# A change to a kernel

A Trainium2 kernel in raw Bass. Each change is traced through the code before it is run; then its result is given, and at the end why.

## The inputs

The reference program's inputs, by name, type and shape:

~~~text
L0_attn_x: float32 [2, 2048, 256]
L0_attn_Wq: float32 [256, 256]
L0_attn_bq: float32 [256]
L0_attn_Wk: float32 [256, 256]
L0_attn_bk: float32 [256]
L0_attn_Wv: float32 [256, 256]
L0_attn_bv: float32 [256]
L0_attn_Wo: float32 [256, 256]
L0_attn_bo: float32 [256]
L0_ffn_gamma_x: float32 [256]
L0_ffn_gamma_slot: float32 [256]
L0_ffn_slot_embeds: float32 [8, 128, 256]
L0_ffn_w1: float32 [256, 1024]
L0_ffn_w2: float32 [1024, 256]
L0_c: float32 [2, 256]
L0_wmod: float32 [256, 1536]
L1_attn_ln_gamma: float32 [256]
L1_attn_ln_beta: float32 [256]
L1_attn_W_in: float32 [256, 1160]
L1_attn_b_in: float32 [1160]
L1_attn_A_log: float32 [8]
L1_attn_D_skip: float32 [8]
L1_attn_dt_bias: float32 [8]
L1_attn_W_out: float32 [512, 256]
L1_attn_b_out: float32 [256]
L1_ffn_gate_w: float32 [16, 256]
L1_ffn_Wg: float32 [16, 512, 256]
L1_ffn_Wu: float32 [16, 512, 256]
L1_ffn_Wd: float32 [16, 256, 512]
L1_ffn_Ws_g: float32 [512, 256]
L1_ffn_Ws_u: float32 [512, 256]
L1_ffn_Ws_d: float32 [256, 512]
L1_c: float32 [2, 256]
L1_wmod: float32 [256, 1536]
~~~

## The kernel

This version passes the check below. Parts that the changes do not touch are left out, as marked.

~~~python
import concourse.bass as bass
from concourse import mybir
from contextlib import ExitStack
F32 = mybir.dt.float32
BF16 = mybir.dt.bfloat16
I32 = mybir.dt.int32
ALU = mybir.AluOpType
FR = mybir.dt.float32r
ACT = mybir.ActivationFunctionType
AX = mybir.AxisListType.X
P = 128
B, T, C = 2, 2048, 256
CH = C // P
NTB = T // P
# ... lines 15 to 20 left out
WINDOW = 16
# ... lines 22 to 26 left out
USED = []
def setup(nc, ctx):
    def sb(name, shape, dt=F32):
        return ctx.enter_context(nc.sbuf_tensor(name, shape, dt))
    def ps(name, shape, dt=F32):
        return ctx.enter_context(nc.psum_tensor(name, shape, dt))
    def sem(name):
# ... lines 34 to 43 stand in the diff
    nc.tensor.matmul(out, ah, bh, start=start, stop=False)
    nc.tensor.matmul(out, al, bh, start=False, stop=False)
    return nc.tensor.matmul(out, ah, bl, start=False, stop=stop)
# ... lines 47 to 56 left out
def finish_stats(nc, chain, powed, m, n0, n1, eps=LN_EPS):
# ... lines 58 to 70 left out
    def gpsimd():
        pool.wait_ge(chain, 7)
        pool.tensor_tensor(rstd, rstd, m.neghalf[:, n0:n1], ALU.pow).then_inc(powed, 1)
    return vector, gpsimd
def attention(nc, m, w):
    scale = float(C) ** -0.5
    with ExitStack() as ctx:
        sb, ps, sem = setup(nc, ctx)
# ... lines 79 to 139 left out
        block = ctx.enter_context(nc.Block())
# ... lines 141 to 223 left out
        gate = {0: None, 1: 0, 2: 1}
# ... lines 225 to 227 left out
        def _(sp):
            chunk = lambda v, c: v[:, c * 512:(c + 1) * 512].rearrange("(h p) n -> p h n", p=P)
            xt = w["x"].rearrange("(t p) c -> p t c", p=P)
            sp.dma_start(cc[:], w["c_cols"].rearrange("l p h b -> p l h b")).then_inc(s["c_in"], 16)
            sp.dma_start(wm[0][0], chunk(w["wmod0"], 0)).then_inc(wm_in[0][0], 16)
            sp.dma_start(m.x[:, tile(0):tile(0) + GT, :], xt[:, tile(0):tile(0) + GT, :]).then_inc(x_in[0], 16)
            sp.dma_start(wm[0][1], chunk(w["wmod0"], 1)).then_inc(wm_in[0][1], 16)
            sp.dma_start(m.x[:, tile(1):tile(1) + GT, :], xt[:, tile(1):tile(1) + GT, :]).then_inc(x_in[1], 16)
            sp.dma_start(wm[0][2], chunk(w["wmod0"], 2)).then_inc(wm_in[0][2], 16)
            for c in range(NMOD // 2):
                sp.dma_start(wm[1][c], chunk(w["wmod1"], c)).then_inc(wm_in[1][c], 16)
            for p in range(2, NGR):
                sp.dma_start(m.x[:, tile(p):tile(p) + GT, :], xt[:, tile(p):tile(p) + GT, :]).then_inc(x_in[p], 16)
            sp.dma_start(m.se, w["slot_embeds"].rearrange("(t p) c -> p t c", p=P)).then_inc(s["slots_in"], 16)
            sp.dma_start(gamma[:], w["gamma_slot"].partition_broadcast(P)).then_inc(s["slots_in"], 16)
            sp.wait_ge(s["lo_done"], at["m", len(MODS) - 1, 0] + 1)
            for k in range(NMOD):
                sp.dma_start(m.mod_dram[1][:, k, :], rows[k]).then_inc(s["stored"], 16)
            sp.wait_ge(s["stored"], 16 * NMOD)
            sp.wait_ge(s["gated"], B)
            sp.wait_ge(s["gated_rows"], B)
            sp.dma_start(gx, w["gamma_x"].partition_broadcast(P)).then_inc(s["gx_in"], 16)
            sp.wait_ge(s["x_done"], NT - NTB // 2)
            sp.dma_start(m.x_dram[:, NTB // 2:NTB, :], m.x[:, NT - NTB // 2:NT, :]).then_inc(s["stored"], 16)
            sp.wait_ge(s["stored"], 16 * NMOD + 16)
            sp.wait_ge(s["x_done"], NT)
        @block.gpsimd
        def _(pool):
# ... lines 256 to 259 left out
            nc.gpsimd.affine_select(out=m.ident[:], in_=m.ident[:], compare_op=ALU.not_equal, fill=1.0,
                                    base=0, pattern=[[-1, P]], channel_multiplier=1).then_inc(s["shaped"], 1)
            pool.wait_ge(s["shaped"], 1)
            nc.gpsimd.tensor_copy(m.identb[:], m.ident[:])
            nc.gpsimd.affine_select(out=m.mask[:], in_=m.mask[:], compare_op=ALU.is_ge, fill=NEG,
                                    base=WINDOW - P, pattern=[[1, 2 * P]], channel_multiplier=-1).then_inc(s["shaped"], 1)
# ... lines 266 to 268 left out
                nc.gpsimd.tensor_tensor(m.rstd[:, group], m.rstd[:, group], m.neghalf[:, group], ALU.pow).then_inc(s["powed"], 1)
# ... lines 270 to 305 left out
        def _(pe):
# ... lines 307 to 345 left out
            def turn(job):
                _, p, o = job
# ... lines 348 to 354 left out
            def turn_embeddings(job):
                _, k, half = job
# ... lines 357 to 361 left out
            def query(job):
                _, p, o = job
# ... lines 364 to 369 left out
            def value(job):
                _, p, o = job
# ... lines 372 to 403 left out
            def transposes(job):
                _, n, g = job
# ... lines 406 to 410 left out
            def weighted(job):
                _, n, g = job
# ... lines 413 to 440 left out
        def _(act):
# ... lines 442 to 537 left out
        def _(dve):
# ... lines 539 to 624 left out
            def update(n):
                b, it = ROWS[n]
                t, two = b * NTB + it, slice(n % 2, n % 2 + 1)
                dve.wait_ge(s["exp_done"], n + 1)
                nc.vector.reciprocal(rden[:, two], esum[:, two]).then_inc(s["rden_done"], 1)
                dve.wait_ge(s["rden_done"], n + 1)
                dve.wait_ge(s["rowed"], (own_q(n)[0] + 1) * GT)
                dve.wait_ge(s["pv_done"], probs_to[n + 1])
                nc.vector.scalar_tensor_tensor(out=m.x[:, t, :], in0=pO[:], scalar=rden[:, two], in1=m.x[:, t, :],
                                               op0=ALU.mult, op1=ALU.add).then_inc(s["x_done"], 1)
# ... lines 635 to 639 left out
            def stats(p):
# ... lines 641 to 751 left out
STATE, HEADS = 64, 8
INNER = 2 * C
# ... lines 754 to 760 left out
def soft_mixture(nc, m, w):
    with ExitStack() as ctx:
        sb, ps, sem = setup(nc, ctx)
        KB = 1024
# ... lines 765 to 804 left out
        m.cs = placed("cs", [P, NT, 4, HEADS], kept + 2 * W_BYTES)
        m.upto, cumT, m.after, m.ones = [placed(n, [P, P], kept + 22 * KB + k * KB // 2) for k, n in enumerate(("upto", "cumT", "after", "ones"))]
# ... lines 807 to 815 left out
        f_e, f_u, f_d, f_z, f_l, f_dA, f_cum = [placed("f_" + n, [P, P], area + (20 + 10 * (k // 4)) * KB + k % 4 * KB // 2)
# ... lines 817 to 824 left out
        PAIRS = NTB // 2
# ... lines 826 to 830 left out
        m.last_rows = [uh_[1][:, q % 2] for q in range(PAIRS - 2, PAIRS)]
# ... lines 832 to 844 left out
        names = ("stat_chain stat_powed centred normed squared clamped powed xn_done xT_ready xT_high xT_low "
                 "l_ready part_done max_done nmax_done exp_done raw_done top_done t_ready t_copied_a t_copied_d sl_ready rsum_done sl_scaled e_high "
                 "h_ready h_done y_ready y_done ones_done mt_ready rmax_done tops_kept tops_in shifted p_done o_ready "
                 "crs_done x_done w_in x_out x_back st_done small_in mods_in u_bias u_chain u_pow "
                 "u_cent u_h u_st u_mv u_var u_pow2 u_nb u_un u_add u_gate u_x u_last "
# ... lines 850 to 856 stand in the diff
        NH = NTB // 2
        parts = [("w1", 0), ("w1", 1), ("slots", 0), ("w2", 0), ("w2", 1)] + [("hid", n) for n in range(3)] + [("slots", 1)]
        parts += [("hid", n) for n in range(3, SH * HT)]
# ... lines 860 to 862 left out
        def staged(b, g):
            return (pT[:], upper_half)[g % 2] if b else (pT[:], pO[:], upper_half, pT[:])[g]
# ... lines 865 to 883 left out
        DECAYS = [(0, NTB, (0, "dt", PAIRS - 1, 0)), (NTB, NTB + m.decayed, (1, "dt", m.decayed // 2 - 1, 0))]
        dt_, wdt_, ecum_, cums_ = [m.cs[:, :, k, :] for k in range(4)]
        def decay_cols(k):
            a, z, _ = DECAYS[k]
# ... lines 888 to 903 left out
        def _(sp):
# ... lines 905 to 955 left out
            sp.wait_ge(s["y_ready"], B * E)
# ... lines 957 to 959 left out
            def decay_rows(k):
                sp.wait_ge(s["f_cumT"], k + 1)
                a, z, _ = DECAYS[k]
                sp.dma_start(m.cum_dram[a * HEADS:z * HEADS, :], cumT[0:(z - a) * HEADS, :]).then_inc(s["f_out"], 16)
            def first_stage():
                sp.wait_ge(s["o_ready"], B * NTB)
                sp.wait_ge(s["f_kept"], 1)
                sp.wait_ge(s["f_out"], 16)
                sp.wait_ge(s["f_turned"], 2)
                sp.dma_start(m.csb[:, 0], m.cs[:, 0]).then_inc(s["bb_in"], 16)
# ... lines 970 to 972 left out
            for q in range(PAIRS):
# ... lines 974 to 978 left out
                if q == 1:
                    sp.wait_ge(u_out[0], 16 * (PAIRS // 2 + 1))
# ... lines 981 to 984 left out
            sp.wait_ge(s["bb_in"], 48)
            sp.wait_ge(s["bias_in"], 32)
# ... lines 987 to 994 stand in the diff
                b, q = n // PAIRS, n % PAIRS
                tiles = slice(b * NTB + 2 * q, b * NTB + 2 * q + 2)
                pool.wait_ge(s["u_chain"], 7 * (n + 1))
                nc.gpsimd.tensor_tensor(m.rstd[:, tiles], m.rstd[:, tiles], m.neghalf[:, 0:2], ALU.pow).then_inc(s["u_pow"], 1)
            def state_rows(b):
                power(b * PAIRS)
                for q in range(PAIRS):
                    n = b * PAIRS + q
                    h, xq = rows_of(b, q), m.x[:, b * NTB + 2 * q:b * NTB + 2 * q + 2, :]
                    pool.wait_ge(s["u_var"], n + 1)
                    nc.gpsimd.tensor_tensor(urs[:, q % 2], urs[:, q % 2], m.neghalf[:, 0:2], ALU.pow).then_inc(s["u_pow2"], 1)
                    if q + 1 < PAIRS:
                        power(n + 1)
                    if b and q >= PAIRS - 3:
                        continue
                    pool.wait_ge(s["u_un"], n + 1)
                    nc.gpsimd.tensor_tensor(h, h, over(ubout[b][:], 2), ALU.add).then_inc(s["u_add"], 1)
                    pool.wait_ge(s["u_add"], n + 1)
# ... lines 1013 to 1018 stand in the diff
                    for g in range(NG):
                        pool.wait_ge(s["clamped"], g + 1)
                        nc.gpsimd.tensor_tensor(ss[:, g % 2], ss[:, g % 2], m.neghalf[:, 0:GT], ALU.pow).then_inc(s["powed"], 1)
                    state_rows(0)
                pool.wait_ge(s["h_ready"], (b + 1) * SH * HT)
                for a in range(SH):
                    nc.gpsimd.memset(sp_[a][:].rearrange("p (e c) -> p e c", c=PW)[:, :, C:PW], 1.0).then_inc(s["ones_done"], 1)
            pool.wait_ge(s["sl_ready"], B * E)
            for v in (m.upto, m.after, m.ones):
                nc.gpsimd.memset(v[:], 1.0).then_inc(s["ones_set"], 1)
            pool.wait_ge(s["ones_set"], 3)
            nc.gpsimd.affine_select(out=m.upto[:], in_=m.upto[:], compare_op=ALU.is_ge, fill=0.0,
                                    base=0, pattern=[[1, P]], channel_multiplier=-1).then_inc(s["shaped"], 1)
            nc.gpsimd.affine_select(out=m.after[:], in_=m.after[:], compare_op=ALU.is_gt, fill=0.0,
                                    base=0, pattern=[[-1, P]], channel_multiplier=1).then_inc(s["shaped"], 1)
            pool.wait_ge(s["y_ready"], B * E)
            state_rows(1)
        @block.vector
        def _(dve):
            def modulate(b, g):
                if g >= 2:
                    dve.wait_ge(s["xn_done"], XN_PARTS + (g - 1) * GT)
                else:
                    dve.wait_ge(s["y_ready"], b * E)
# ... lines 1043 to 1145 left out
            def update(b, t):
                n = b * NTB + t + 1
                r, xt = crs[:, t % 2:t % 2 + 1], m.x[:, b * NTB + t, :]
                dve.wait_ge(s["o_ready"], n)
                nc.vector.reciprocal(r, pO[:, t % 2, C:PW]).then_inc(s["crs_done"], 1)
                dve.wait_ge(s["crs_done"], n)
                nc.vector.scalar_tensor_tensor(out=xt, in0=pO[:, t % 2, 0:C], scalar=r, in1=xt,
                                               op0=ALU.mult, op1=ALU.add).then_inc(s["x_done"], 1)
                dve.wait_ge(s["x_done"], n)
                nc.vector.bn_stats(m.st[:, b * NTB + t, :], xt).then_inc(s["st_done"], 1)
# ... lines 1156 to 1227 left out
                nc.vector.tensor_scalar_add(u, e, 1.0).then_inc(s["f_u"], 1)
                dve.wait_ge(s["f_u"], k + 1)
                nc.vector.tensor_scalar_add(d, u, -1.0).then_inc(s["f_chain"], 1)
                dve.wait_ge(s["f_chain"], CHAIN * k + 1)
                nc.vector.tensor_scalar(z, d, 0.0, None, ALU.is_equal).then_inc(s["f_chain"], 1)
                dve.wait_ge(s["f_chain"], CHAIN * k + 2)
                nc.vector.tensor_tensor(d, d, z, ALU.add).then_inc(s["f_chain"], 1)
                dve.wait_ge(s["f_chain"], CHAIN * k + 3)
                nc.vector.reciprocal(d, d).then_inc(s["f_chain"], 1)
                nc.vector.tensor_tensor(z, z, e, ALU.mult).then_inc(s["f_chain"], 1)
                dve.wait_ge(s["f_chain"], CHAIN * k + 4)
                nc.vector.tensor_tensor(d, d, e, ALU.mult).then_inc(s["f_chain"], 1)
# ... lines 1240 to 1244 left out
                nc.vector.tensor_tensor(l, l, d, ALU.mult).then_inc(s["f_chain"], 1)
                dve.wait_ge(s["f_chain"], CHAIN * k + 7)
                dve.wait_ge(s["f_chain"], CHAIN * k + 5)
                nc.vector.tensor_tensor(l, l, z, ALU.add).then_inc(s["f_chain"], 1)
# ... lines 1249 to 1261 left out
                nc.vector.tensor_copy(f_cum[:, cols], decay_bank(k, 0)).then_inc(s["f_kept"], 1)
# ... lines 1263 to 1267 left out
                nc.vector.tensor_copy(cumT[0:rows, :], pL[0:rows, (2 + k) * GW:(2 + k) * GW + P]).then_inc(s["f_cumT"], 1)
# ... lines 1269 to 1430 left out
        def _(act):
# ... lines 1432 to 1615 left out
        def _(pe):
# ... lines 1617 to 1736 left out
                nc.tensor.matmul(decay_bank(k, 2)[0:STATE], m.ones[:, 0:STATE], dA, start=True, stop=True).then_inc(s["f_cum"], 1)
# ... lines 1738 to 1740 left out
                nc.tensor.transpose(pL[0:cols.stop, (2 + k) * GW:(2 + k) * GW + P], f_cum[:, cols], m.ident[:]).then_inc(s["f_turned"], 1)
# ... lines 1742 to 1845 left out
BITS = 30
RADIX = 16
HB = 4
KB = 1024
# ... lines 1850 to 1860 left out
def state_space(nc, m, w):
    with ExitStack() as ctx:
        sb, ps, sem = setup(nc, ctx)
        winh, winl, wogh, wogl, cumb = m.winh, m.winl, m.wogh, m.wogl, m.cumb
        uh, ul = m.uh, sb("g_ul", [P, B, CH, P], FR)
        cs, et = m.csb, m.etb
# ... lines 1867 to 1872 left out
        xs, dtx, xw, xD, zr, y = [wide6[:, k] for k in range(6)]
# ... lines 1874 to 1876 left out
        H = sb("g_H", [P, B, INNER])
        yh, yl = sb("g_yh", [P, INNER // P, P], FR), sb("g_yl", [P, INNER // P, P], FR)
        dskip = sb("g_dskip", [P, HEADS])
# ... lines 1880 to 1882 left out
        py, pi, pst, pyT = [ps("g_p" + n, [P, 512]) for n in ("y", "i", "st", "yT")]
# ... lines 1884 to 1886 left out
        NL = (NTB - m.decayed) * HEADS
        neg, cumT = sb("g_neg", [P, HEADS]), m.late_cumT
        f_e, f_u, f_d, f_z, f_l, f_dA, f_cum = [sb("g_f" + n, [P, NL]) for n in ("e", "u", "d", "z", "l", "dA", "cum")]
        by_head = lambda v: v[:].rearrange("p (t h) -> p t h", h=HEADS)
        dt_, wdt_, ecum_, cums_ = [m.cs[:, late, k, :] for k in range(4)]
        gw, minus_gw = sb("h_gw", [P, CH, EX]), sb("h_mgw", [P, CH, EX])
        mv, rs = sb("h_mv", [P, 2, 2]), sb("h_rs", [P, 2, 1])
        mn, sm, ex = sb("h_mn", [P, 2, 1]), sb("h_sm", [P, 2, 1]), sb("h_ex", [P, 2, EX])
# ... lines 1895 to 1911 stand in the diff
        NJ = NTB * B
        LAST = NJ + 8
        SPLITS = (25, 27, 29)
        PRIMED = 3
        tile = lambda n: n % B * NTB + n // B
# ... lines 1917 to 1928 stand in the diff
                if tile(n) == late.start:
                    sp.wait_ge(s["f_kept"], 1)
                    sp.wait_ge(s["f_out"], 16)
                if n >= B:
                    sp.wait_ge(s["dd_done"], (n - 1) * HEADS)
                    sp.wait_ge(s["t1_done"], n - 1)
                    sp.wait_ge(s["hs_done"], n - 1)
                    sp.wait_ge(s["xw_done"], n - 1)
                sp.dma_start(cs[:, b], m.cs[:, t]).then_inc(cs_in[b], 16)
                sp.dma_start(et[:, b], m.etot[:, t]).then_inc(cs_in[b], 16)
                sp.dma_start(cumb[:, b].rearrange("p h t -> p (h t)"),
                             m.cum_dram[t * HEADS:(t + 1) * HEADS, :].rearrange("h t -> (h t)").partition_broadcast(P)).then_inc(cs_in[b], 16)
            def rows(r):
                sp.wait_ge(s["sc_done"], r + 1)
                late_row = r >= NJ - HB
                sp.dma_start(m.y_dram[:, tile(r), :], m.x[:, tile(r), :]).then_inc(m.kept_late if late_row else kept_out[r // (NJ // 2)], 16)
                sp.dma_start(m.rows.rearrange("(t p) c -> p t c", p=P)[:, tile(r), :],
                             hx[:, r % HB]).then_inc(m.rows_late if late_row else rows_out[r % HB], 16)
# ... lines 1947 to 1949 left out
            sp.dma_start(gw[:], w["gate_wT"].rearrange("(h p) n -> p h n", p=P)).then_inc(s["gate_in"], 16)
# ... lines 1951 to 1955 left out
            sp.dma_start(m.mod[:, :, SB:GB + 1, :].rearrange("p b m c -> p b (m c)"),
                         m.mod_dram[1][:, SB:GB + 1, :].rearrange("b m c -> b (m c)").partition_broadcast(P)).then_inc(s["mods_in"], 16)
            stage(4)
            for dst, src in ((m.wg, w["Ws_gT"]), (m.wu, w["Ws_uT"]), (m.wd, w["Ws_dT"])):
                sp.dma_start(dst[:], src.rearrange("(h p) n -> p h n", p=P)).then_inc(s["shared_in"], 16)
            sp.wait_ge(s["f_cumT"], 1)
            sp.dma_start(m.cum_dram[late.start * HEADS:late.stop * HEADS, :], cumT[0:NL, :]).then_inc(s["f_out"], 16)
            for n in range(5, LAST):
# ... lines 1964 to 1967 left out
            sp.wait_ge(s["shared_in"], 48)
            for q in range(HB):
# ... lines 1970 to 2022 stand in the diff
                if n >= B:
                    act.wait_ge(s["ip_ready"], n - 2)
                    act.wait_ge(u_in[tile(n) * P // (T // 2)], 16)
                nc.scalar.copy(uh[:, n % B], turned(n)).then_inc(s["uh_done"], 1)
            def evacuate(n):
                b = n % B
                act.wait_ge(s["ip_ready"], n)
                act.wait_ge(s["st_ready"], max(n - 1, 0))
                nc.scalar.copy(bc[:, b, :, 0:STATE], pbc.rearrange("p (k n) -> p k n", k=2)).then_inc(s["bc_copied"], 1)
                act.wait_ge(s["xD_done"], max(n - 1, 0))
                for cols, src in px:
                    last = nc.scalar.copy(xs[:, b, cols], src)
                last.then_inc(s["xs_copied"], 1)
                act.wait_ge(s["yg_done"], max(n - 1, 0))
                nc.scalar.activation(zr[:, b], pz[:], ACT.Tanh, scale=0.5).then_inc(s["th_done"], 1)
                if is_job(n + 1):
                    act.wait_ge(s["xs_copied"], n + 1)
                    nc.scalar.copy(slabs[2], m.bias[:, 2 * SLAB:DT0]).then_inc(s["px_set"], 1)
            def gate_bias(n):
                act.wait_ge(s["zr_done"], n)
                act.wait_ge(s["xs_copied"], n)
                nc.scalar.copy(m.pL[:, P:P + 2 * SLAB], m.bias[:, 0:2 * SLAB]).then_inc(s["pz_set"], 1)
# ... lines 2045 to 2048 left out
            def by_state(n):
                act.wait_ge(s["bt_ready"], n + 1)
                act.wait_ge(s["i_ready"], max(n - 1, 0))
                nc.scalar.copy(bcT[:, n % B].rearrange("p a t -> p (a t)"), pbt[:, 0:2 * P]).then_inc(s["bt_copied"], 1)
# ... lines 2053 to 2099 left out
            def first_gelu(f):
# ... lines 2101 to 2103 left out
            def split_high(k):
# ... lines 2105 to 2148 left out
        def _(dve):
# ... lines 2150 to 2156 left out
            def gates(n):
                dve.wait_ge(s["th_done"], n + 1)
                nc.vector.scalar_tensor_tensor(out=zr[:, n % B], in0=zr[:, n % B], scalar=1.0, in1=pz[:],
                                               op0=ALU.add, op1=ALU.mult).then_inc(s["zr_done"], 1)
            def masked(n):
                dve.wait_ge(s["g_ready"], n + 1)
                nc.vector.tensor_tensor(gm[:, n % B], pbt[:, 2 * P:3 * P], m.upto[:], ALU.mult).then_inc(s["gm_done"], 1)
# ... lines 2164 to 2173 left out
                nc.vector.tensor_tensor(heads(y[:, b]), heads(pi[:]), wide(cs[:, b, 2]), ALU.mult).then_inc(s["t1_done"], 1)
# ... lines 2175 to 2180 left out
                    nc.vector.tensor_tensor(h, h, over(m.last_bout[:], 2), ALU.add).then_inc(s["last_rows"], 1)
                if part == 1:
                    dve.wait_ge(s["last_rows"], 3 * i + 1)
                    nc.vector.tensor_tensor(h, h, over(m.last_gate, 2), ALU.mult).then_inc(s["last_rows"], 1)
                if part == 2:
                    dve.wait_ge(s["last_rows"], 3 * i + 2)
                    nc.vector.tensor_tensor(xq, xq, h, ALU.add).then_inc(s["last_rows"], 1)
# ... lines 2188 to 2193 left out
            def update(n):
                b = n % B
                dve.wait_ge(s["hs_done"], n + 1)
                dve.wait_ge(s["st_ready"], n + 1)
                nc.vector.tensor_tensor(H[0:STATE, b], H[0:STATE, b], pst[0:STATE, :], ALU.add).then_inc(s["h_done"], 1)
# ... lines 2199 to 2202 left out
                nc.vector.tensor_tensor(y[:, b], py[:], y[:, b], ALU.add).then_inc(s["t2_done"], 1)
# ... lines 2204 to 2209 left out
                nc.vector.bn_stats(m.st[:, tile(n), :], xt).then_inc(s["stats"], 1)
# ... lines 2211 to 2213 left out
                nc.vector.bn_aggr(mv[:, r % 2], m.st[:, tile(r), :]).then_inc(s["mv_done"], 1)
                dve.wait_ge(s["mv_done"], r + 1)
                nc.vector.tensor_scalar(rs[:, r % 2], mv[:, r % 2, 1:2], LN_EPS, None, ALU.add).then_inc(s["ve_done"], 1)
# ... lines 2217 to 2230 left out
                nc.vector.tensor_reduce(mn[:, r % 2], pg, AX, ALU.min).then_inc(s["mn_done"], 1)
# ... lines 2232 to 2235 left out
                nc.vector.tensor_scalar(hx[:, r % HB, C:ROW], ex[:, r % 2], sm[:, r % 2], None, ALU.mult).then_inc(s["sc_done"], 1)
# ... lines 2237 to 2239 left out
                nc.vector.tensor_copy(m.sc[quarter, u % GT * P:(u % GT + 1) * P], pS[quarter, :]).then_inc(s["s_copied"], 1)
            def late_ratio():
                dve.wait_ge(s["f_exp"], 2)
                nc.vector.tensor_scalar_add(f_u[:], f_e[:], 1.0).then_inc(s["f_u"], 1)
                dve.wait_ge(s["f_u"], 1)
                nc.vector.tensor_scalar_add(f_d[:], f_u[:], -1.0).then_inc(s["f_chain"], 1)
                dve.wait_ge(s["f_chain"], 1)
                nc.vector.tensor_scalar(f_z[:], f_d[:], 0.0, None, ALU.is_equal).then_inc(s["f_chain"], 1)
                dve.wait_ge(s["f_chain"], 2)
                nc.vector.tensor_tensor(f_d[:], f_d[:], f_z[:], ALU.add).then_inc(s["f_chain"], 1)
                dve.wait_ge(s["f_chain"], 3)
                nc.vector.reciprocal(f_d[:], f_d[:]).then_inc(s["f_chain"], 1)
                nc.vector.tensor_tensor(f_z[:], f_z[:], f_e[:], ALU.mult).then_inc(s["f_chain"], 1)
                dve.wait_ge(s["f_chain"], 4)
                nc.vector.tensor_tensor(f_d[:], f_d[:], f_e[:], ALU.mult).then_inc(s["f_chain"], 1)
# ... lines 2255 to 2257 left out
                nc.vector.tensor_tensor(f_l[:], f_l[:], f_d[:], ALU.mult).then_inc(s["f_chain"], 1)
                dve.wait_ge(s["f_chain"], 7)
                dve.wait_ge(s["f_chain"], 5)
                nc.vector.tensor_tensor(f_l[:], f_l[:], f_z[:], ALU.add).then_inc(s["f_chain"], 1)
# ... lines 2262 to 2269 left out
            def late_kept():
# ... lines 2271 to 2273 left out
                nc.vector.tensor_copy(cums_, f_pc.rearrange("p (t h) -> p t h", h=HEADS)).then_inc(s["f_kept"], 1)
            def late_turned():
                dve.wait_ge(s["f_turned"], 1)
                dve.wait_ge(s["g_ready"], 5)
                nc.vector.tensor_copy(cumT[0:NL, :], f_pT).then_inc(s["f_cumT"], 1)
            def split_low(k):
                dve.wait_ge(s["split_high"], k + 1)
                dst, src, high = ((m.wgl[:], m.wg[:], m.wgh[:]), (m.wul[:], m.wu[:], m.wuh[:]),
                                  (m.hTr[:, :, 0:GW], m.hT[:, :, 0:GW], m.first_high[0][:]))[k]
                nc.vector.tensor_tensor(dst, src, high.bitcast(F32), ALU.subtract).then_inc(s["split_low"], 1)
            def first_gain():
                dve.wait_ge(s["shared_in"], 48)
                dve.wait_ge(s["mods_in"], 16)
                nc.vector.tensor_tensor(m.wd[:], m.wd[:], over(m.mod[:, 0, GB, :], FT), ALU.mult)
            def first_hidden(f):
                dve.wait_ge(s["first_gelu"], f + 1)
                dve.wait_ge(s["t2_done"], NJ)
                nc.vector.tensor_tensor(m.shared_hid[:, 0, f], xw[:, f], first[1][f][:], ALU.mult)
            def bit_values():
                nc.vector.memset(m.base, 1 << (BITS - 1)).then_inc(s["base"], 1)
                dve.wait_ge(s["base"], 1)
                dve.wait_ge(s["shifts"], 1)
                nc.vector.tensor_tensor(m.bits, m.base.to_broadcast([P, BITS]), m.bits, ALU.logical_shift_right)
            identq = m.ident[:].rearrange("p (q r) -> p q r", r=RX)
            def same_expert():
                nc.vector.tensor_reduce(m.same[:, 0, :], identq.rearrange("p q r -> p r q"), AX, ALU.add).then_inc(s["groups"], 1)
                dve.wait_ge(s["groups"], 1)
                nc.vector.tensor_copy(m.same[:, 1:GT, :], m.same[:, 0:1, :].to_broadcast([P, GT - 1, RX]))
            def quarters_below():
                nc.vector.memset(m.below[:, 0, :], 0.0)
                nc.vector.tensor_copy(m.below[:, 1, :], identq[:, 0, :]).then_inc(s["below0"], 1)
                dve.wait_ge(s["below0"], 1)
                nc.vector.tensor_tensor(m.below[:, 2, :], m.below[:, 1, :], identq[:, 1, :], ALU.add).then_inc(s["below1"], 1)
# ... lines 2307 to 2314 stand in the diff
            masked(0)
            for n in range(LAST):
                if is_job(n - 2):
# ... lines 2318 to 2320 left out
                if n < PRIMED - 1:
                    gates(n + 1)
# ... lines 2323 to 2340 left out
                if is_job(n):
                    update(n)
                if n == 0:
                    last_residual(1, 2)
                if n >= PRIMED - 1 and is_job(n + 1):
                    gates(n + 1)
# ... lines 2347 to 2374 left out
        def _(pe):
            def project(n):
                b = n % B
                pe.wait_ge(s["ul_done"], n)
                pe.wait_ge(s["px_set"], n)
                for i in (2, 1, 0):
                    if i == 1:
                        pe.wait_ge(s["pz_set"], n)
# ... lines 2383 to 2387 left out
                last.then_inc(s["ip_ready"], 1)
            def state_rows(n):
                for k in range(2):
                    last = nc.tensor.transpose(pbt[:, k * P:(k + 1) * P], bc[:, n % B, k, :], m.ident[:])
                last.then_inc(s["bt_ready"], 1)
            def await_bc(n):
                pe.wait_ge(s["bc_copied"], n + 1)
                pe.wait_ge(s["gm_done"], n)
            def correlate(n):
                b = n % B
                pe.wait_ge(s["bt_copied"], n + 1)
                nc.tensor.matmul(pbt[:, 2 * P:3 * P], bcT[:, b, 0, :], bcT[:, b, 1, :], start=True, stop=True).then_inc(s["g_ready"], 1)
            def turn_y(n):
                pe.wait_ge(s["yg_done"], n + 1)
# ... lines 2402 to 2404 left out
                last.then_inc(s["yT_ready"], 1)
            def states(n):
                b = n % B
# ... lines 2408 to 2413 stand in the diff
                    await_bc(n + 1)
                pe.wait_ge(s["s_copied"], max((n - 5) // B, 0))
                if n == 3:
                    pe.wait_ge(s["f_kept"], 1)
                nc.tensor.matmul(pst[:], bc[:, b, 0, :], xw[:, b], start=True, stop=True).then_inc(s["st_ready"], 1)
            def within(n):
                b = n % B
                pe.wait_ge(s["m_done"], n + 1)
                pe.wait_ge(s["dtx_done"], n + 1)
                pe.wait_ge(s["t2_done"], n)
                pe.wait_ge(s["ex_done"], max(n - 3, 0))
                for h in range(HEADS):
                    last = nc.tensor.matmul(py[:, h * HD:(h + 1) * HD], mt[:, h, :], dtx[:, b, h * HD:(h + 1) * HD],
                                            start=True, stop=True)
                last.then_inc(s["y_ready"], 1)
# ... lines 2429 to 2435 left out
            def turn_rows(r):
                pe.wait_ge(s["normed"], r + 1)
                pe.wait_ge(s["hT_copied"], r)
                pe.wait_ge(s["t1_done"], min(r + 4, NJ))
                for k in range(CH):
                    last = nc.tensor.transpose(pT[:, k * P:(k + 1) * P], hx[:, r % HB, k * P:(k + 1) * P], m.ident[:])
                last.then_inc(s["hT_ready"], 1)
            def logits(r):
                if r == 0:
                    pe.wait_ge(s["gate_done"], 1)
                pe.wait_ge(s["hT_copied"], r + 1)
# ... lines 2447 to 2456 left out
                nc.tensor.transpose(pS, by_tile[:, u % 2, :], m.ident[:]).then_inc(s["s_ready"], 1)
# ... lines 2458 to 2462 left out
                nc.tensor.matmul(f_pt, m.ones[:, 0:STATE], f_dA[:], start=True, stop=True).then_inc(s["f_cum"], 1)
            def late_turn():
                pe.wait_ge(s["f_kept"], 1)
                nc.tensor.transpose(f_pT, f_cum[:], m.ident[:]).then_inc(s["f_turned"], 1)
# ... lines 2467 to 2509 left out
def experts(nc, m, w, out, banks, shared_stored):
# ... lines 2511 to 2516 left out
    s, gathered, w_in, added = m.ks, m.gathered, m.w_in, m.added
# ... lines 2518 to 2698 left out
def shared_and_choice(nc, m, w, out):
    with ExitStack() as ctx:
        sb, ps, sem = setup(nc, ctx)
# ... lines 2702 to 2704 left out
        prefix, cand, add, follow = [sb("i_" + n, [P, 1], I32) for n in ("prefix", "cand", "add", "follow")]
        bits, io, lid, dmask, same, below = m.bits, m.io, m.lid, m.dmask, m.same, m.below
# ... lines 2707 to 2732 left out
        block = ctx.enter_context(nc.Block())
        NJ = NG * B
# ... lines 2735 to 2767 left out
        def _(sp):
            def store(g):
                sp.wait_ge(s["ob_done"], g + 1)
                sp.dma_start(out.rearrange("(t p) c -> p t c", p=P)[:, tiles(g), :], m.xr[g % 2][:]).then_inc(stored, 16)
                if g + 2 < NJ:
                    sp.wait_ge(stored, 16 * (g + 1))
                    residual(g + 2)
            def residual(g):
                sp.dma_start(m.xr[g % 2][:], m.y_dram[:, tiles(g), :]).then_inc(x_in[g % 2], 16)
            sp.dma_start(wd[1][:], w["Ws_dT"].rearrange("(h p) n -> p h n", p=P)).then_inc(m.wd_again, 16)
            residual(0)
            sp.wait_ge(m.kept_late, 16 * HB)
            residual(1)
            load_expert(sp, m, w, 0)
            load_expert(sp, m, w, 1)
            for g in range(5):
                store(g)
            sp.wait_ge(s["ix"], 1)
            for q in range(NQ):
                sp.dma_start(rows[q * 16:(q + 1) * 16, :].rearrange("r (a b) -> r a b", a=8), ix[:, q, :]).then_inc(s["rows_in"], 16)
            for g in range(5, NJ):
                store(g)
            of_sync(sp)
        @block.gpsimd
        def _(pool):
            g = nc.gpsimd
            g.memset(dmask, 1.0).then_inc(s["dm"], 1)
            pool.wait_ge(s["dm"], 1)
            g.affine_select(out=dmask, in_=dmask, compare_op=ALU.is_ge, fill=0.0, base=0,
                            pattern=[[-RADIX, 8]], channel_multiplier=1).then_inc(s["dm"], 1)
            pool.wait_ge(s["dm"], 2)
            g.affine_select(out=dmask, in_=dmask, compare_op=ALU.is_ge, fill=0.0, base=RADIX - 1,
                            pattern=[[RADIX, 8]], channel_multiplier=-1).then_inc(s["dm"], 1)
            pool.wait_ge(m.rows_late, 16 * HB)
            pool.wait_ge(s["listed"], 1)
            gather_expert(nc, m, 0)
            gather_expert(nc, m, 1)
            of_gpsimd(pool)
        @block.scalar
        def _(act):
            def places(c):
                act.wait_ge(s["R0"], (c + 1) * NTB // CHUNKS)
                one = merged(part(R, c)[:, :, :, 1, :])
                nc.scalar.activation(one, one, ACT.Copy, scale=lid).then_inc(s["R1"], 1)
            def next_high(g):
                nc.scalar.copy(high(g), m.hT[:, :, tokens(g)]).then_inc(s["x_high"], 1)
            next_high(1)
            for n in range(DONE, NJ * FT):
                act.wait_ge(s["gu_ready"], made(n + 1))
                act.wait_ge(s["hid_done"], made(n - 1))
                nc.scalar.activation(act_g[:, n % 2], pg[:, n % 2], ACT.Gelu).then_inc(s["gelu_done"], 1)
                if n % FT == 0 and n // FT + 1 < NJ:
                    next_high(n // FT + 1)
                if n == 5 * FT:
                    places(0)
                if n == 5 * FT + 1:
                    places(1)
                if n == 5 * FT + 3:
                    places(2)
                if n == 6 * FT:
                    places(3)
                if n == 6 * FT + 2:
                    act.wait_ge(s["red"], 1)
                    act.wait_ge(m.w_in[0], 48)
                if 6 * FT + 2 <= n < 6 * FT + 5:
                    j = n - 6 * FT - 2
                    nc.scalar.copy(m.wh[0][:, j], m.wf[:, 0, j]).then_inc(m.ks["wh_done"], 1)
                if n == NJ * FT - 1:
                    act.wait_ge(m.ks["t_ready"], 1)
                    nc.scalar.copy(m.xh[:, 0], pT).then_inc(m.ks["xh_done"], 1)
            of_scalar(act)
        @block.tensor
        def _(pe):
# ... lines 2841 to 2855 left out
            def products():
                pe.wait_ge(s["R1"], CHUNKS)
                pe.wait_ge(s["A0"], CHUNKS)
                for q in range(NQ):
                    for t in range(NTB):
                        last = nc.tensor.matmul(pI[:, q], A[:, t, q * 8:(q + 1) * 8, :].rearrange("p e a -> p (e a)"),
                                                R[:, t, q * 8:(q + 1) * 8].rearrange("p e k b -> p (e k b)"),
                                                start=t == 0, stop=t == NTB - 1)
                last.then_inc(s["i_ready"], 1)
# ... lines 2865 to 2917 left out
        def _(dve):
# ... lines 2919 to 2930 left out
                v.scalar_tensor_tensor(out=add[:], in0=ptotal, scalar=float(CAP), in1=bit, op0=ALU.is_ge, op1=ALU.mult).then_inc(s["add"], 1)
# ... lines 2932 to 3055 left out
def program(nc, a, out):
    m = Shared()
    USED.clear()
# ... lines 3059 to 3065 left out
    with ExitStack() as ctx:
        sb, ps, sem = setup(nc, ctx)
# ... lines 3068 to 3072 left out
        m.neghalf, m.st = sb("neghalf", [P, NT]), sb("st", [P, NT, 6])
        m.mean, m.rstd, m.tmp = sb("mean", [P, NT]), sb("rstd", [P, NT]), sb("tmp", [P, NT])
        m.idx = sb("idx", [P, 2 * RX], I32)
        with ExitStack() as scope:
            sb, _, _ = setup(nc, scope)
# ... lines 3078 to 3080 left out
            with ExitStack() as inner:
                sb, _, _ = setup(nc, inner)
                m.wqkh, m.wqkl = sb("wqkh", [P, CH, C], FR), sb("wqkl", [P, CH, C], FR)
                m.wvoh, m.wvol = sb("wvoh", [P, B, CH, C], FR), sb("wvol", [P, B, CH, C], FR)
# ... lines 3085 to 3097 stand in the diff
            m.uT, m.sc = sb("uT", [P, CH, B * T]), sb("sc", [P, GW])
            m.hT, m.uT_at = m.uT, nc.sbuf_base - (CH * B * T + GW) * 4
            m.wg, m.wu, m.wd = sb("ws_g", [P, CH, FE]), sb("ws_u", [P, CH, FE]), sb("ws_d", [P, FT, C])
            m.rows = nc.dram_tensor("rows_dram", [B * T, ROW], F32).ap()
            lows_at = nc.sbuf_base - 3 * 4 * KB
            split = lambda name, shape, offset, dt=FR: nc.alloc_sbuf_tensor_at("ws_" + name, shape, dt, offset=offset)
            m.wgh, m.wuh = split("gh", [P, CH, FE], m.x_at), split("uh", [P, CH, FE], m.x_at + 4 * KB)
            m.wgl, m.wul = split("gl", [P, CH, FE], lows_at), split("ul", [P, CH, FE], lows_at + 4 * KB)
            m.bits, m.base = m.mean[:, 0:BITS].bitcast(I32), m.mean[:, BITS:BITS + 1].bitcast(I32)
            m.io, m.lid, m.dmask = m.tmp[:, 0:RADIX], m.tmp[:, RADIX:RADIX + 1], m.rstd[:, 0:8]
            m.same, m.below = [m.mod[:, 0, GA, k * P:(k + 1) * P].rearrange("p (q r) -> p q r", r=RX) for k in range(2)]
            m.hTr = split("hTr", [P, CH, B * T], m.uT_at)
            m.first_high = [split(f"high{k}", [P, CH, GW], m.x_at + (16 + 4 * k) * KB) for k in range(2)]
            m.xr = [split(f"xr{k}", [P, GT, C], m.x_at + (24 + 4 * k) * KB, F32) for k in range(2)]
            with ExitStack() as inner:
                sb, _, _ = setup(nc, inner)
                m.hx = sb("h_hx", [P, HB, ROW])
                assert nc.sbuf_base <= m.area_at + 30 * KB - 512
                sb("g_cumb_kept", [P, (m.area_at + 30 * KB - 512 + 8 * KB - nc.sbuf_base) // 4])
                m.uh = sb("g_uh", [P, B, CH, P], FR)
                m.late_cumT = sb("g_late_cumT", [P, P])
                sb("g_kept", [P, (m.area_at + 88 * KB - nc.sbuf_base) // 4])
# ... lines 3120 to 3126 stand in the diff
            m.area = sb("k_area", [P, 54 * KB // 4])
            area_at = nc.sbuf_base - 54 * KB
            at = lambda name, shape, offset, dt=FR: nc.alloc_sbuf_tensor_at("k_" + name, shape, dt, offset=offset)
# ... lines 3130 to 3136 left out
            names = ("t_ready xh_done xl_done wh_done wl_done gu_ready gelu_done hid_done hh_done hl_done o_ready eo_done score_kept "
                     "part_ready part_done gate_ready").split()
            m.ks = {n: sem("k_" + n) for n in names}
            m.stored, m.wd_again = sem("k_stored"), sem("k_wd_again")
            m.gathered, m.w_in, m.added = [[sem(f"k_{n}{k}") for k in range(2)] for n in ("gathered", "w_in", "added")]
# ... lines 3142 to 3175 left out
~~~

## The check

Each version is built for the chip and then run in the instruction-level simulator with its race detector on. The run must end, and the outputs must be finite and agree with the reference within bounds. A version can fail by a data race, a semaphore race, a deadlock, NaN or inf, wrong values, a read of memory that it has not written, or a refusal by the build. The simulator fills memory that was never written with NaN and refuses most reads of bytes that still belong to an earlier tile. The race detector takes semaphore waits and drains, with what follows from them, as order. Queue order serves between TensorE's matmuls and transposes, except in the row-tile case below; on another engine it does not order a compute instruction's write after an earlier compute instruction's read, whatever the distance. It also counts as data races, when nothing orders them, two engines on one PSUM bank and 32-partition quadrant, reads included; two matmuls from different row tiles of one tiling mode into one bank and quadrant; and two Pool instructions in which different Q7 cores both read or both write the same 16 partitions, the cores being counted from each operand's start partition. A wait on an engine's compute instruction covers its earlier compute instructions. Most reads of SBUF or PSUM bytes last written under another tensor's name are refused, padding included.

## Change 1, to the kernel above

~~~diff
--- before.py
+++ after.py
@@ -34,10 +34,10 @@
         USED.append(nc.alloc_semaphore(name))
         return USED[-1]
     return sb, ps, sem
-def recycle(nc):
-    nc.clear_and_free_semaphores(list(USED))
+def spent():
+    done = list(USED)
     USED.clear()
-    nc.all_engine_barrier()
+    return done
 def over(row, n):
     return row.unsqueeze(1).to_broadcast([row.shape[0], n, row.shape[-1]])
 def exact_matmul(nc, out, ah, al, bh, bl, start, stop):
@@ -850,7 +850,7 @@
                  "win_in winh winl wout_in gates_in wog wogh ones_set shaped bias_in bb_in u0_in "
                  "vectors_in f_exp f_u f_chain f_log f_dA f_cum f_sums f_kept f_turned f_cumT f_out").split()
         s = {n: sem("d_" + n) for n in names}
-        u_out = [sem(f"d_u_out{k}") for k in range(2)]
+        u_out = m.u_out
         block = ctx.enter_context(nc.Block())
         last_vector, last_gpsimd = finish_stats(nc, s["stat_chain"], s["stat_powed"], m, NTB, NT)
         HALF = T // 2
@@ -987,8 +987,6 @@
             sp.wait_ge(s["u0_in"], 16 * B)
             sp.wait_ge(s["f_out"], 32)
             sp.wait_ge(s["w_in"], 32 * B)
-            for k in range(2):
-                sp.wait_ge(u_out[k], 16 * PAIRS)
         @block.gpsimd
         def _(pool):
             def power(n):
@@ -1013,6 +1011,7 @@
                     nc.gpsimd.tensor_tensor(h, h, over(umod[b][:, GA], 2), ALU.mult).then_inc(s["u_gate"], 1)
                     pool.wait_ge(s["u_gate"], n + 1)
                     nc.gpsimd.tensor_tensor(xq, xq, h, ALU.add).then_inc(s["u_x"], 1)
+            nc.clear_and_free_semaphores(m.attention_sems)
             for b in range(B):
                 if b:
                     last_gpsimd()
@@ -1895,17 +1894,20 @@
         pT, pg, pS = pi[:, 0:CH * P], py[:, 0:EX], pst[:, 0:P]
         f_pc, f_ps, f_pt, f_pT = pst[:, P:P + NL], pst[:, 2 * P:2 * P + NL], pst[0:STATE, 3 * P:3 * P + NL], pbt[0:NL, 3 * P:4 * P]
         staged = lambda n: (n + 1) // B * 48
-        names = ("loaded px_set pz_set split_high split_low gain0 first_ready first_gelu base shifts bits groups same below0 below1 below ip_ready bc_copied xs_copied th_done bt_ready bt_copied g_ready gm_done "
+        names = ("loaded px_set pz_set ip_ready bc_copied xs_copied th_done bt_ready bt_copied g_ready gm_done "
                  "zr_done zeroed dd_done le_done m_done dtx_done xw_done xD_done i_ready st_ready y_ready "
                  "t1_done t2_done added hs_done h_done yg_done yT_ready yh_done yl_done o_ready x_done uh_done ul_done "
-                 "gate_in shared_in gate_done stats mv_done ve_done powed scaled normed hT_ready hT_copied "
-                 "lg_ready mn_done ex_done rc_done sc_done bt2_done s_ready s_copied last_rows "
-                 "a_in mods_in f_exp f_neg f_u f_chain f_log f_dA f_cum f_sums f_kept f_turned f_cumT f_out").split()
+                 "gate_in gate_done last_rows a_in mods_in").split()
+        row_names = ("stats mv_done ve_done powed scaled normed hT_ready hT_copied "
+                     "lg_ready mn_done ex_done rc_done sc_done bt2_done s_ready s_copied shared_in "
+                     "split_high split_low gain0 first_ready first_gelu base shifts bits groups same below0 below1 below").split()
+        late_names = "f_exp f_neg f_u f_chain f_log f_dA f_cum f_sums f_kept f_turned f_cumT f_out".split()
         s = {n: sem("g_" + n) for n in names}
+        late_s = {n: nc.alloc_semaphore("g_" + n) for n in late_names}
+        s |= late_s
         u_in = [sem(f"g_u_in{k}") for k in range(2 * B)]
         cs_in = [sem(f"g_cs_in{b}") for b in range(B)]
-        rows_out = [sem(f"g_rows{q}") for q in range(HB)]
-        kept_out = [sem(f"g_kept_out{k}") for k in range(2)]
+        rows_out, kept_out = [], []
         block = ctx.enter_context(nc.Block())
         heads = lambda t: t.rearrange("p (h d) -> p h d", h=HEADS)
         wide = lambda col, p=P: col.unsqueeze(2).to_broadcast([p, HEADS, HD])
@@ -1917,12 +1919,68 @@
         turned = lambda n: m.uT[:, :, tile(n) * P:(tile(n) + 1) * P] if n >= B else m.u0[:, n]
         is_job = lambda n: 0 <= n < NJ
         first = [[m.pL[:, (2 * h + f) * GW:(2 * h + f + 1) * GW] for f in range(2)] for h in range(2)]
+        @block.gpsimd
+        def _(pool):
+            def products(n):
+                b = n % B
+                pool.wait_ge(s["xs_copied"], n + 1)
+                pool.wait_ge(cs_in[b], staged(n))
+                pool.wait_ge(s["y_ready"], max(n - 1, 0))
+                nc.gpsimd.tensor_tensor(heads(dtx[:, b]), heads(xs[:, b]), wide(cs[:, b, 0]), ALU.mult).then_inc(s["dtx_done"], 1)
+                pool.wait_ge(s["st_ready"], max(n - 1, 0))
+                nc.gpsimd.tensor_tensor(heads(xw[:, b]), heads(xs[:, b]), wide(cs[:, b, 1]), ALU.mult).then_inc(s["xw_done"], 1)
+            def skip(n):
+                b = n % B
+                pool.wait_ge(s["added"], max(n - 1, 0))
+                nc.gpsimd.tensor_tensor(heads(xD[:, b]), heads(xs[:, b]), wide(dskip[:]), ALU.mult).then_inc(s["xD_done"], 1)
+            def add_skip(n):
+                b = n % B
+                pool.wait_ge(s["xD_done"], n + 1)
+                pool.wait_ge(s["t1_done"], n + 1)
+                nc.gpsimd.tensor_tensor(y[:, b], y[:, b], xD[:, b], ALU.add).then_inc(s["added"], 1)
+            def gate(n):
+                b = n % B
+                pool.wait_ge(s["t2_done"], n + 1)
+                nc.gpsimd.tensor_tensor(y[:, b], y[:, b], zr[:, b], ALU.mult).then_inc(s["yg_done"], 1)
+            def inverse_root(r):
+                pool.wait_ge(s["ve_done"], r + 1)
+                nc.gpsimd.tensor_tensor(rs[:, r % 2], rs[:, r % 2], m.neghalf[:, 0:1], ALU.pow).then_inc(s["powed"], 1)
+            def constants():
+                g = nc.gpsimd
+                g.iota(m.bits, pattern=[[1, BITS]], base=0, channel_multiplier=0).then_inc(s["shifts"], 1)
+                g.iota(m.io, pattern=[[1, RADIX]], base=0, channel_multiplier=0, allow_small_or_imprecise_dtypes=True)
+                g.iota(m.lid, pattern=[[0, 1]], base=0, channel_multiplier=1, allow_small_or_imprecise_dtypes=True)
+            nc.clear_and_free_semaphores(m.mixture_sems)
+            s.update({n: sem("g_" + n) for n in row_names})
+            rows_out.extend(sem(f"g_rows{q}") for q in range(HB))
+            kept_out.extend(sem(f"g_kept_out{k}") for k in range(2))
+            pool.wait_ge(s["loaded"], 16)
+            products(0)
+            skip(0)
+            for n in range(LAST):
+                if n == 2:
+                    constants()
+                if n == 16:
+                    nc.clear_and_free_semaphores(list(late_s.values()))
+                if is_job(n - 2):
+                    inverse_root(n - 2)
+                if is_job(n + 1):
+                    products(n + 1)
+                if is_job(n):
+                    add_skip(n)
+                if is_job(n + 1):
+                    skip(n + 1)
+                if is_job(n):
+                    gate(n)
         @block.sync
         def _(sp):
             sp.dma_start(neg[:], w["A_log"].partition_broadcast(P)).then_inc(s["a_in"], 16)
             sp.dma_start(dskip[:], w["D_skip"].partition_broadcast(P)).then_inc(s["loaded"], 16)
             def inputs(k):
                 cols = slice(k * T // 2, (k + 1) * T // 2)
+                for parity in range(2):
+                    if k >= 2:
+                        sp.wait_ge(m.u_out[parity], 16 * (NTB // 4 * B - (2 if k == 2 else 0)))
                 sp.dma_start(m.uT[:, :, cols], m.uT_dram[:, :, cols]).then_inc(u_in[k], 16)
             def stage(n):
                 b, t = n % B, tile(n)
@@ -1970,53 +2028,6 @@
                 sp.wait_ge(rows_out[q], 16 * (NJ // HB - 1))
             sp.wait_ge(kept_out[0], 16 * NJ // 2)
             sp.wait_ge(kept_out[1], 16 * (NJ // 2 - HB))
-        @block.gpsimd
-        def _(pool):
-            def products(n):
-                b = n % B
-                pool.wait_ge(s["xs_copied"], n + 1)
-                pool.wait_ge(cs_in[b], staged(n))
-                pool.wait_ge(s["y_ready"], max(n - 1, 0))
-                nc.gpsimd.tensor_tensor(heads(dtx[:, b]), heads(xs[:, b]), wide(cs[:, b, 0]), ALU.mult).then_inc(s["dtx_done"], 1)
-                pool.wait_ge(s["st_ready"], max(n - 1, 0))
-                nc.gpsimd.tensor_tensor(heads(xw[:, b]), heads(xs[:, b]), wide(cs[:, b, 1]), ALU.mult).then_inc(s["xw_done"], 1)
-            def skip(n):
-                b = n % B
-                pool.wait_ge(s["added"], max(n - 1, 0))
-                nc.gpsimd.tensor_tensor(heads(xD[:, b]), heads(xs[:, b]), wide(dskip[:]), ALU.mult).then_inc(s["xD_done"], 1)
-            def add_skip(n):
-                b = n % B
-                pool.wait_ge(s["xD_done"], n + 1)
-                pool.wait_ge(s["t1_done"], n + 1)
-                nc.gpsimd.tensor_tensor(y[:, b], y[:, b], xD[:, b], ALU.add).then_inc(s["added"], 1)
-            def gate(n):
-                b = n % B
-                pool.wait_ge(s["t2_done"], n + 1)
-                nc.gpsimd.tensor_tensor(y[:, b], y[:, b], zr[:, b], ALU.mult).then_inc(s["yg_done"], 1)
-            def inverse_root(r):
-                pool.wait_ge(s["ve_done"], r + 1)
-                nc.gpsimd.tensor_tensor(rs[:, r % 2], rs[:, r % 2], m.neghalf[:, 0:1], ALU.pow).then_inc(s["powed"], 1)
-            def constants():
-                g = nc.gpsimd
-                g.iota(m.bits, pattern=[[1, BITS]], base=0, channel_multiplier=0).then_inc(s["shifts"], 1)
-                g.iota(m.io, pattern=[[1, RADIX]], base=0, channel_multiplier=0, allow_small_or_imprecise_dtypes=True)
-                g.iota(m.lid, pattern=[[0, 1]], base=0, channel_multiplier=1, allow_small_or_imprecise_dtypes=True)
-            pool.wait_ge(s["loaded"], 16)
-            products(0)
-            skip(0)
-            for n in range(LAST):
-                if n == 2:
-                    constants()
-                if is_job(n - 2):
-                    inverse_root(n - 2)
-                if is_job(n + 1):
-                    products(n + 1)
-                if is_job(n):
-                    add_skip(n)
-                if is_job(n + 1):
-                    skip(n + 1)
-                if is_job(n):
-                    gate(n)
         @block.scalar
         def _(act):
             def high(n):
@@ -2307,8 +2318,10 @@
                 dve.wait_ge(s["below1"], 1)
                 nc.vector.tensor_tensor(m.below[:, 3, :], m.below[:, 2, :], identq[:, 2, :], ALU.add)
             low(1)
-            nc.vector.memset(H[:], 0.0)
             gates(0)
+            for k in range(2):
+                dve.wait_ge(m.u_out[k], 16 * NTB // 4 * B)
+            nc.vector.memset(H[:], 0.0).then_inc(s["zeroed"], 1)
             nc.vector.memset(by_tile, 0.0)
             for part in range(3):
                 last_residual(0, part)
@@ -2408,6 +2421,8 @@
                 pe.wait_ge(s["h_done"], n)
                 pe.wait_ge(s["t1_done"], n)
                 pe.wait_ge(s["hT_copied"], max(n - 3, 0))
+                if n == 0:
+                    pe.wait_ge(s["zeroed"], 2)
                 nc.tensor.matmul(pi[:], bcT[:, b, 1, :], H[:, b], start=True, stop=True).then_inc(s["i_ready"], 1)
                 pe.wait_ge(s["xw_done"], n + 1)
                 if is_job(n + 1):
@@ -3085,13 +3100,15 @@
                 m.qb, m.wr, m.kq = sb("qb", [P, CH]), sb("wr", [P, C]), sb("kq", [P, 1])
                 m.identb = sb("identb", [P, P], BF16)
                 attention(nc, m, a)
+            m.attention_sems = spent()
             m.csb = m.mod[:, 1, GA, 0:B * 4 * 8].rearrange("p (b k h) -> p b k h", b=B, k=4)
             m.etb = m.mod[0:64, 1, GA, B * 4 * 8:B * 5 * 8].rearrange("p (b h) -> p b h", b=B)
             banks = ctx.enter_context(ExitStack())
             _, ps, _ = setup(nc, banks)
             m.pL = ps("pL", [P, T])
+            m.u_out = [nc.alloc_semaphore(f"d_u_out{k}") for k in range(2)]
             soft_mixture(nc, m, a)
-        recycle(nc)
+        m.mixture_sems = spent()
         with ExitStack() as scope:
             sb, _, _ = setup(nc, scope)
             m.rows_late, m.kept_late = nc.alloc_semaphore("rows_late"), nc.alloc_semaphore("kept_late")
@@ -3120,7 +3137,7 @@
                 m.dlm = sb("g_dlm", [P, 3, HEADS, P])
                 state_space(nc, m, a)
             banks.close()
-            recycle(nc)
+            spent()
             sb, _, sem = setup(nc, scope)
             NTOK, WN = B * CAP // P, CH * FE
             m.xe, m.wf = sb("k_xe", [P, 2, NTOK, ROW]), sb("k_wf", [P, 2, 3, WN])
~~~

### Trace

1. Hunks, in order.
- `recycle` (clear, free, barrier) becomes `spent()`, which only returns and empties `USED`.
- The mixture's `u_out` comes from `m.u_out`, allocated outside `USED`.
- The mixture's SP drops its two final waits `u_out[k] >= 16 * PAIRS`.
- The mixture's Pool clears and frees `m.attention_sems` before its `for b` loop.
- The state-space names are split into `names`, `row_names` and `late_names`; `rows_out` and `kept_out` start empty.
- The Pool block moves ahead of SP. It clears the mixture's semaphores, creates the row names, and clears the late ones at `n == 16`.
- SP's `inputs(k)` waits on `m.u_out` for k >= 2.
- DVE moves the memset of `H` after `gates(0)` and two `u_out` waits, with an increment of `zeroed`.
- PE waits `zeroed >= 2` before the first read of `H`.
- `program` uses `spent()` three times, and the barriers are gone.

2. Does anything hold the phases apart without `all_engine_barrier`? The old `recycle` cleared first and only then ran the barrier. That clear came straight after `soft_mixture` returned, so it already needed all engines finished. Attention and the mixture were also adjacent with no `recycle` between them. Both facts make the end of `nc.Block()` the meeting point. That rendezvous remains.

3. Attention semaphores are now cleared early in the mixture. Attention's printed SP tail ends with `stored >= 16 * NMOD + 16`, covering its printed stores. Its input loads are used by computation inside attention, though many of those waits are left out. The mixture uses its own dictionary with a `d_` prefix. The `d_` semaphores were allocated before the attention ids were freed, so no id is shared inside this block. Any semaphore made in lines 3059 to 3072 is unseen.

4. `m.u_out` totals. `PAIRS = 16 // 2 = 8`, B = 2, two parities. The old final wait was 16 * 8 = 128 per parity. DVE's new wait is `16 * NTB // 4 * B` = 256 // 4 * 2 = 128. SP at k = 3 computes 16 * (4 * 2 - 0) = 128, and at k = 2 gives 16 * (8 - 2) = 96. All are reachable, since the stores were issued in the mixture, so these waits cannot close a cycle.

5. Are 96 increments enough for `inputs(2)`? It reads columns 2048 to 3071, the first half of batch 1, pairs q = 0..3. Each parity has 4 stores of batch 0 plus 2 of these, which is 6, or 96. The Trainium skill's DMA page warns that a later transfer on a shared semaphore can fill an earlier one's count. Here that would need store 7 in flight before store 6 lands. The semaphores go by parity, like the two-slot buffers (`q % 2`), and the passing wait `u_out[0] >= 16 * (PAIRS // 2 + 1)` = 80 is also an intermediate value with later stores behind it. The store issue lines are left out, so this stays a small residue.

6. `inputs(0)` and `inputs(1)` have no `u_out` wait. They need batch 0, 64 per parity. For parity 0 the mixture's SP waited for 80. For parity 1 the refill waits of batch 1 are not printed. The visible lines show no fault.

7. SBUF under a late store. The mixture's last stores may still be reading when the new block starts. `H` is now written only after both waits for 128. Addresses of `g_ul`, `wide6`, `dskip` and `neg` against the stores' source cannot be formed from the printed lines.

8. `H` against PE. Formerly the memset preceded `gates(0)`, whose `zr_done` reaches PE through `gate_bias` and `pz_set`. That path no longer covers it. The new route is `memset(H[:], 0.0).then_inc(s["zeroed"], 1)` to `if n == 0: pe.wait_ge(s["zeroed"], 2)`. Does anyone supply the second increment? The printed `by_tile` memset has none. `zeroed` stood in the old names while the old memset of `H` had no increment, so another user sits in omitted lines. With one there, the total is 2 and the wait needs both. With none, PE would hang. The presence of the name favours the first, but it is not proved.

9. Could `zeroed >= 2` form a cycle? DVE reaches the memset after `low(1)` and `gates(0)`. `gates(0)` needs `th_done >= 1`, from `evacuate(0)`, fed by the first projection. Neither depends on `states(0)`. DVE's H update waits on `st_ready`, behind PE's read. No cycle appears.

10. Row semaphores may reuse ids that Pool clears in this same block. Can an increment come before the clear?
- `shared_in`: SP issues it after `stage(4)`, which waits `xw_done >= 3`. Pool raises that after its clear.
- `shifts`: raised by Pool itself at n = 2.
- `stats` through `sc_done`, `rows_out` and `kept_out` follow computed rows, hence `dtx_done`.
- `split_high` for the weights is naturally behind `shared_in`.
- `base`, `groups`, `below0`: their calls are in omitted loop lines. The DVE prelude printed before `masked(0)` uses none of them. After `update(0)`, `st_ready` is behind `xw_done` and so behind the clear.
- `gate_in`, `a_in`, `loaded` and `last_rows`, which can be used earlier, stay in `names`, and so does `mods_in`.

11. Are any waits on row names early? `states(0)` does `wait_ge(s["hT_copied"], max(n - 3, 0))`, value 0, before its `xw_done` wait. A zero wait is met by any value, and no increment decides it. Whether the detector compares it with the clear is not stated; a small semaphore-race risk remains. `ex_done` in `within(0)` comes after `dtx_done`, and `s_copied` comes after `xw_done`.

12. Late semaphores are cleared at n = 16. At iteration 15 Pool ran `products(16)`, so `cs_in[0] >= (17 // 2) * 48` = 384 and SP has issued stage 16. It also ran `gate(15)`, so `t2_done >= 16`. PE's `f_kept` wait at n = 3 is long past. SP's `f_cumT` wait sits before stage 5. The wait on `f_out` sits at n = 2 * decayed + 1. For decayed = 2, 4 or 6 that is 5, 9 or 13, all earlier than 16. A value of 8 would give 17 and hang, but `decayed` is in omitted lines. Placing the `f_cumT` wait directly before stage 5 points to a small value.

13. Name resolution. `s |= late_s` and `s.update` change the same dictionary, and the Pool block stands before SP. `rows_out` and `kept_out` are filled there by `extend`. The three name groups together reproduce the old list.

14. Semaphore space. About 84 mixture names plus about 58 state-space ones and a few persistent ones is under 150 against the 256 on the core, of which some are reserved. The rows then reuse or add 34 or so. After state space the `g_` ids stay allocated, near 80, and the `k_` set adds 25. The `i_` list is unseen. The final ids come from cleared or untouched semaphores, so they begin at 0.

15. Weighing. Every printed dependence opened by the removed waits has a replacement. The riskiest new access is the memset of `H` over space a late store may read, closed by `dve.wait_ge(m.u_out[k], 16 * NTB // 4 * B)`, with its reader closed by `zeroed >= 2`. The leftover risks are a semaphore race around the mid-block clear, then an SBUF race with a late store, then a hang on `zeroed`. The forecast is a pass.

Verdict before the run: it passes the check (chance of passing: 72 in 100).

### Result

The version passed the check. It also gave the right result on a Trainium2 chip.

## Why change 1 passed

A near version failed with a data race:

~~~text
RaceCondition: Single-core race (core 0)
READ(g_H) without proper synchronization with prior op WRITE(g_H) which is DVE instruction #1478, but this READ is only synchronized with DVE instructions through #1477.
Prior Instruction I-12336 : DVE Memset wait:S[d_u_out1]>=128 out=[dt.float32@g_H_set:[[1024, 128], [1, 1024]]] mode=Const constant=0 
Current Instruction I-13934 :  PE Matmult wait:S[g_hT_copied]>=0 out=[dt.float32@g_pi_set:[[512, 128], [1, 512]]] in=[dt.float32@g_H_set:[[1024, 128], [1, 512]], dt.float32@g_bcT_set+128:[[512, 128], [1, 128]]] start_tensor_calc=True stop_tensor_calc=True tile_size=(128, 128) tile_position=(0, 0)  update:S[g_i_ready]++1
~~~

From that version to this one:

~~~diff
--- before.py
+++ after.py
@@ -2322,5 +2322,5 @@
             for k in range(2):
                 dve.wait_ge(m.u_out[k], 16 * NTB // 4 * B)
-            nc.vector.memset(H[:], 0.0)
+            nc.vector.memset(H[:], 0.0).then_inc(s["zeroed"], 1)
             nc.vector.memset(by_tile, 0.0)
             for part in range(3):
@@ -2422,4 +2422,6 @@
                 pe.wait_ge(s["t1_done"], n)
                 pe.wait_ge(s["hT_copied"], max(n - 3, 0))
+                if n == 0:
+                    pe.wait_ge(s["zeroed"], 2)
                 nc.tensor.matmul(pi[:], bcT[:, b, 1, :], H[:, b], start=True, stop=True).then_inc(s["i_ready"], 1)
                 pe.wait_ge(s["xw_done"], n + 1)
~~~

The easiest break was the move of `nc.vector.memset(H[:], 0.0)` behind `gates(0)` and the two `m.u_out` waits. In the kernel before the change the memset preceded `gates(0)`. The increment of `zr_done` in `gates(0)` reaches PE through `gate_bias` and `pz_set`, and the check counts a wait on an engine's compute instruction as covering its earlier compute instructions.

After the move that route ends one instruction short. The near version's message says so: the memset is DVE instruction #1478 and PE was synchronized only through #1477, which is likely the one in `gates(0)`. PE's `I-13934` read `g_H` with nothing ordering it after `I-12336`.

This version gives the memset `.then_inc(s["zeroed"], 1)` and puts `pe.wait_ge(s["zeroed"], 2)` before the first `matmul(pi[:], ...)`. The deciding rule is in the check's terms and the message: a read on another engine must follow a wait that covers the write. The architecture page of the Trainium skill agrees that engines run independently and meet only through semaphores.

The value 2 needs a second increment, which no printed line shows. The pass implies that one exists, since otherwise PE would stop. The memset's own late place is kept by `dve.wait_ge(m.u_out[k], 16 * NTB // 4 * B)`, that is 128, as in the message's `S[d_u_out1]>=128`. What happens without those waits is not run.

The trace in hindsight. The forecast was right. Step 8 decided it: it saw that the `zr_done` route no longer covers `H` and named the new wait.

Step 12 is false in "A value of 8 would give 17 and hang". In `stage(17)` the waits on `f_kept` and `f_out` stand before those on `dd_done`, `t1_done`, `hs_done` and `xw_done`, and stage 16 was issued before the clear. SP could pass first, so that case would be an unordered clear, not a certain hang. Step 3 is inexact in that attention's printed SP tail ends with `x_done >= NT`, after the `stored` wait that it names. Step 14's "34 or so" recounts to 36: 30 row names, four `rows_out`, two `kept_out`. Its 25 for the `k_` set recounts to 24: 16 names, two single ones and three pairs. It also left out the unseen attention semaphores held beside the mixture's.

The pass settles, for the simulator, the second `zeroed` increment, the zero-value `hT_copied` wait and the late clear. Steps 2, 3, 5, 6, 7, 8, 10, 12 and 14 rested partly on left-out lines or inference.

To carry over. When an initializing write moves later on its engine, check whether the increment that carried it to a reader on another engine now comes before it; if so, look for an increment on the write or on a later compute instruction of its engine and a wait on it before the first read.
